# A change to a kernel

A Trainium2 kernel in raw Bass for eight cores. Each change is traced through the code before it is run; then its result is given, and at the end why.

## The inputs

From the reference program:

~~~python
kernel_name = 'mk_decoder_preln_d1_seqx_r8_67efe1'
~~~

The reference program's inputs, by name, type and shape, before any split over the cores:

~~~text
x: float32 [8, 256, 128]
ctx_1024: float32 [8, 256, 128]
mask_SxS2_ff0: float32 [256, 256]
L0_attn_qk_w: float32 [128, 256]
L0_attn_qk_b: float32 [256]
L0_attn_v_w: float32 [128, 128]
L0_attn_cproj_w: float32 [128, 128]
L0_attn_resid_gain: float32 [1, 16, 1, 1]
L0_attn_skip_gain: float32 [1, 16, 1, 1]
L0_attn_centre_gain: float32 [1, 16, 1, 1]
L0_xattn_qkv_base_w: float32 [384, 384]
L0_xattn_qkv_spline_w: float32 [384, 384, 8]
L0_xattn_qkv_scaler: float32 [384, 384]
L0_xattn_out_base_w: float32 [128, 128]
L0_xattn_out_spline_w: float32 [128, 128, 8]
L0_xattn_out_scaler: float32 [128, 128]
L0_ffn_w_gate: int32 [384, 128]
L0_ffn_w_up: int32 [384, 128]
L0_ffn_w_down: int32 [128, 384]
~~~

## The kernel

This version passes the check below. Parts that the changes do not touch are left out, as marked.

~~~python
from contextlib import ExitStack
import numpy as np
import concourse.bass as bass
from concourse import mybir
from concourse.alu_op_type import AluOpType as ALU
ACT = mybir.ActivationFunctionType
F32 = mybir.dt.float32
F32R = mybir.dt.float32r
BF16 = mybir.dt.bfloat16
I32 = mybir.dt.int32
AX = mybir.AxisListType
CORES, S, D, H = 8, 256, 128, 16
P = 128
NT = S // P
HD = D // H
HL = 4
HG = H // HL
ROWS = P // HL
NB = 8
KP = NB + 1
FT = 3
LEAST = -3.0e38
NEG = -1.0e30
EPS = 1e-5
H_GRID = 0.4
SCALE = 1.0 / float(np.sqrt(HD))
RSQRT_MAGIC = float(0x5F3759DF)
CUBIC = 3.0 / 8.0
RSQRT_SCALE = -0.5 * CUBIC**3
PLANE_ORDER = [k + n for k in range(NB // 2) for n in (0, NB // 2)]
STEPS = PLANE_ORDER[:NB // 2] + [NB] + PLANE_ORDER[NB // 2:]
def constants():
# ... lines 33 to 44 left out
    def packed(m):
        halves = (np.ascontiguousarray(m, dtype=np.float32).view(np.uint32) >> 16).astype(np.uint16)
        return halves.view(np.float32)
# ... lines 48 to 54 left out
    def by_tile(a):
        a = np.tile(np.repeat(a, 2, axis=1).T, (H, 1)).reshape(P, NT, 1, P)
        return np.concatenate([a * SCALE, a], axis=2)
# ... lines 58 to 63 left out
COL, COLS, MASKS, ROPE, UNIFORM = constants()
NCOL = COLS.shape[1]
class Event:
    def __init__(self, sem, per=1, unit=1):
        self.sem, self.per, self.unit = sem, per, unit
    def at(self, t, n=None):
        return (t * self.per + (self.per if n is None else n)) * self.unit
def build(nc, a, out):
    with ExitStack() as ctx:
        def sb(name, shape, dt=F32):
            return ctx.enter_context(nc.sbuf_tensor(name, shape, dt))
        def sem(name):
            return ctx.enter_context(nc.semaphore(name))
        def event(name, per=1, unit=1):
            return Event(sem(name), per, unit)
        def await_(eng, ev, t, n=None):
            eng.wait_ge(ev.sem, ev.at(t, n))
        banks = [ctx.enter_context(nc.psum_tensor(f"bank{n}", [P, 512], F32)) for n in range(8)]
# ... lines 82 to 84 left out
        def col(name):
            c = S + P + COL[name]
            return first[:, c:c + 1]
# ... lines 88 to 108 left out
        def kan_w(n, c):
            return spl[:, n, c] if c < NB else base[:, n]
# ... lines 111 to 124 left out
        def warm_up(pe, n, bank, start=True):
            for _ in range(n):
                nc.tensor.matmul(bank[:], idle_in[:, 0:P], idle_in[:], start=start, stop=True, skip_group_check=True)
        class Norm:
            def __init__(self, name, bank_of):
                self.bank_of = bank_of
                self.v = [sb(f"{name}_v{t}", [P, 15]) for t in range(NT)]
                self.xn = [sb(f"{name}_xn{t}", [P, D]) for t in range(NT)]
                self.xt = sb(f"{name}_xt", [P, NT, P])
                self.step = [sem(f"{name}_step{t}") for t in range(NT)]
                self.normed = event(name + "_normed")
                self.turned = event(name + "_turned")
                self.out = event(name + "_out")
            def dve(self, dve, tiles):
                def parts(t):
                    v = self.v[t]
                    return [v[:, 0:6], v[:, 6:8], v[:, 6:7], v[:, 7:8]] + [v[:, n:n + 1] for n in range(8, 15)]
# ... lines 142 to 180 left out
            def pe(self, pe, t):
                await_(pe, self.normed, t)
                nc.tensor.transpose(self.bank_of[t][:, 0:P], self.xn[t][:], ident).then_inc(self.turned.sem, 1)
            def act(self, act, t):
                await_(act, self.turned, t)
                nc.scalar.activation(self.xt[:, t], self.bank_of[t][:, 0:P], ACT.Copy, scale=RSQRT_SCALE).then_inc(self.out.sem, 1)
# ... lines 187 to 219 left out
            def heads_upto(self, u):
                return sum(len(ls) for _, _, ls, _ in self.units[:u])
            def score_bank(self, u):
                return self.score_banks[u % len(self.score_banks)]
            def turn_bank(self, u):
                return self.turn_banks[u % len(self.turn_banks)]
            def keys_of(self, t, g):
                return keys[self.quads.index((t, g)) % len(keys)]
            def pe_products(self, units, begin):
                most = max(len(self.units[u][2]) for u in units)
                for n in range(most):
                    for u in units:
                        t, g, ls, nk = self.units[u]
                        o = self.score_bank(u)[:].rearrange("p (n k) -> p n k", n=len(ls))
                        rows = slice(g * ROWS, (g + 1) * ROWS)
                        last = nc.tensor.matmul(o[:, n, :], self.q[rows, ls[n], t, :], self.k[rows, 0:nk, :].rearrange("p t k -> p (t k)"),
                                                start=(begin and n == 0), stop=True, skip_group_check=True)
                        if n == len(ls) - 1:
                            last.then_inc(self.s_ready.sem, 1)
            def pe_scores_free(self, pe, units):
                t, g, ls, nk = self.units[units[-1]]
                before = units[-1] - len(self.score_banks)
                if before >= 0:
                    pe.wait_ge(self.e_done, self.heads_upto(before + 1))
                await_(pe, self.q_ready, t, ls[-1] + 1)
                await_(pe, self.k_ready, nk - 1)
            def act_exp(self, act, u):
                t, g, ls, nk = self.units[u]
                width = nk * P
                if u >= len(probs):
                    await_(act, self.t_ready, u - len(probs))
                for n, l in enumerate(ls):
                    h = g * HL + l
                    self.act_wait_max(act, u, n)
                    at = slice(n * width, (n + 1) * width)
                    nc.scalar.activation(probs[u % len(probs)][:, at], self.score_bank(u)[:, at], ACT.Exp,
                                         bias=self.row_max[t][:, h:h + 1], scale=self.sign).then_inc(self.e_done, 1)
            def pe_turn(self, pe, u):
                t, g, ls, nk = self.units[u]
                before = u - len(self.turn_banks)
                if before >= 0:
                    self.wait_out(pe, before)
                o = self.turn_bank(u)
                for n in range(len(ls)):
                    pe.wait_ge(self.e_done, self.heads_upto(u) + n + 1)
                    for kt in range(nk):
                        c = (kt * len(ls) + n) * P
                        last = nc.tensor.transpose(o[:, c:c + P], probs[u % len(probs)][:, (n * nk + kt) * P:(n * nk + kt + 1) * P], ident)
                last.then_inc(self.t_ready.sem, 1)
            def out_parts(self, u):
                t, g, ls, nk = self.units[u]
                dst = self.keys_of(t, g)[:, 0:nk, ls[0]:ls[0] + len(ls), :].rearrange("p t l q -> p t (l q)")
                return dst, self.turn_bank(u)[:].rearrange("p (t c) -> p t c", t=nk)
            def wait_keys_free(self, eng, u):
                n = self.quads.index(self.units[u][0:2])
                if n >= len(keys):
                    eng.wait_ge(self.pv.sem, n - len(keys) + 1)
            def dve_out(self, dve, u):
                dst, src = self.out_parts(u)
                self.wait_keys_free(dve, u)
                await_(dve, self.t_ready, u)
                nc.vector.tensor_copy(dst, src).then_inc(self.out_by_dve, 1)
            def act_out(self, act, u):
                dst, src = self.out_parts(u)
                self.wait_keys_free(act, u)
                await_(act, self.t_ready, u)
                nc.scalar.activation(dst, src, ACT.Copy).then_inc(self.out_by_act, 1)
            def wait_out(self, pe, u):
                by_act = len([n for n in self.act_outs if n <= u])
                if u in self.act_outs:
                    pe.wait_ge(self.out_by_act, by_act)
                else:
                    pe.wait_ge(self.out_by_dve, u + 1 - by_act)
# ... lines 293 to 309 left out
            def act_values(self, act, t, half):
                groups = slice(half * 2, half * 2 + 2)
                await_(act, self.pv, t, half * 2 + 2)
                nc.scalar.activation(o_group[t][:, groups].rearrange("p g q -> p (g q)"), self.values_bank[:, half * 2 * P:(half + 1) * 2 * P],
                                     ACT.Copy).then_inc(self.pv_out.sem, 1)
            def pe_turn_out(self, pe, t):
                for half in range(2):
                    await_(pe, self.pv_out, t, half + 1)
                    for g in range(half * 2, half * 2 + 2):
                        last = nc.tensor.transpose(self.out_banks[t][:, g * P:(g + 1) * P], o_group[t][:, g, :], ident)
                last.then_inc(self.o_turned.sem, 1)
            def dve_divide(self, dve, t):
                await_(dve, self.o_turned, t)
                o = self.out_banks[t][:].rearrange("p (h r) -> p h r", h=H)
                nc.vector.reciprocal(rsum[t][:], o[:, :, HD]).then_inc(self.o_rsum.sem, 1)
                await_(dve, self.o_rsum, t)
                nc.vector.tensor_tensor(o_tok[t][:].rearrange("p (h d) -> p h d", h=H), o[:, :, 0:HD],
                                        rsum[t][:].unsqueeze(2).broadcast_to([P, H, HD]), ALU.mult).then_inc(self.o_norm.sem, 1)
            def pe_flip(self, pe, t):
                bank, c = self.flip_places[t]
                await_(pe, self.o_norm, t)
                nc.tensor.transpose(bank[:, c:c + P], o_tok[t][:], ident).then_inc(self.flipped.sem, 1)
            def act_flip_out(self, act, t):
                bank, c = self.flip_places[t]
                await_(act, self.flipped, t)
                nc.scalar.activation(self.o_feat[:, t], bank[:, c:c + P], ACT.Copy).then_inc(self.flipped_out.sem, 1)
        class SelfAttention(Attention):
            def pe_scores(self, pe, *units):
                self.pe_scores_free(pe, units)
                pe.wait_ge(ld["masks"], 16)
                for u in units:
                    t, g, ls, nk = self.units[u]
                    o = self.score_bank(u)[:].rearrange("p (n k) -> p n k", n=len(ls))[:, :, (nk - 1) * P:]
                    nc.tensor.matmul(o, ident_b, causal_b.unsqueeze(1).broadcast_to([P, len(ls), P]),
                                     start=True, stop=False, skip_group_check=True)
                self.pe_products(units, False)
            def dve_max(self, dve, u):
                t, g, ls, nk = self.units[u]
                h = g * HL + ls[0]
                await_(dve, self.s_ready, u)
                nc.vector.tensor_reduce(self.row_max[t][:, h:h + len(ls)], self.score_bank(u)[:].rearrange("p (n k) -> p n k", n=len(ls)),
                                        AX.X, ALU.max, negate=True).then_inc(self.s_max, 1)
            def act_wait_max(self, act, u, n):
                act.wait_ge(self.s_max, u + 1)
        class CrossAttention(Attention):
            def pe_scores(self, pe, *units):
                self.pe_scores_free(pe, units)
                self.pe_products(units, True)
            def dve_max(self, dve, u):
                t, g, ls, nk = self.units[u]
                await_(dve, self.s_ready, u)
                o = self.score_bank(u)[:].rearrange("p (n k) -> p n k", n=len(ls))
                for n, l in enumerate(ls):
                    h = g * HL + l
                    nc.vector.tensor_tensor_reduce(o[:, n, :], o[:, n, :], mask_q[:, t], -1.0, -LEAST, ALU.add, ALU.min,
                                                   self.row_max[t][:, h:h + 1]).then_inc(self.s_max, 1)
            def act_wait_max(self, act, u, n):
                act.wait_ge(self.s_max, self.heads_upto(u + 1))
        class Splines:
            def __init__(self, name, source, ready, groups, squares, temps=None, planes=None):
                self.source, self.ready_in = source, ready
                self.groups, self.per = groups, 4 // groups
                self.squares = squares
                self.u, self.far, self.near = temps or [[sb(f"{name}_{n}{t}", [P, 4, P]) for t in range(NT)] for n in ("u", "far", "near")]
                self.planes = planes or [sb(f"{name}_planes{t}", [P, KP, P]) for t in range(NT)]
                self.folded = event(name + "_folded", groups)
                self.distance = event(name + "_distance", groups)
                self.clipped = event(name + "_clipped", 2 * groups)
                self.squared = event(name + "_squared", 2)
                self.cubed = event(name + "_cubed", 4)
                self.basis = event(name + "_basis", 2)
                self.tanh_out = event(name + "_tanh_out")
                self.silu = event(name + "_silu")
                self.masked = event(name + "_masked", NB)
                self.order = STEPS
            def at(self, n):
                return slice(n * self.per, (n + 1) * self.per)
            def act_tanh(self, act, t):
                act.wait_ge(*self.ready_in(t))
                nc.scalar.activation(self.planes[t][:, NB], self.source(t), ACT.Tanh, scale=0.5).then_inc(self.tanh_out.sem, 1)
            def act_fold(self, act, t, n):
                act.wait_ge(*self.ready_in(t))
                for k in range(4)[self.at(n)]:
                    last = nc.scalar.activation(self.u[t][:, k], self.source(t), ACT.Abs, bias=col(f"fold{k}"), scale=1.0 / H_GRID)
                last.then_inc(self.folded.sem, 1)
            def act_distance(self, act, t, n):
                u = self.u[t][:, self.at(n)]
                await_(act, self.folded, t, n + 1)
                nc.scalar.activation(u, u, ACT.Abs, bias=col("minus2")).then_inc(self.distance.sem, 1)
            def act_clip(self, act, t, n):
                u = self.u[t][:, self.at(n)]
                await_(act, self.distance, t, n + 1)
                for buf, reach in ((self.far, "plus2"), (self.near, "plus1")):
                    nc.scalar.activation(buf[t][:, self.at(n)], u, ACT.Relu, bias=col(reach), scale=-1.0).then_inc(self.clipped.sem, 1)
            def part(self, i):
                return slice(2 * i, 2 * i + 2)
            def act_square(self, act, t, i):
                await_(act, self.clipped, t, 2 * (i * self.groups // 2 + 1))
                for buf, square in zip((self.far, self.near), self.squares(t, i)):
                    last = nc.scalar.activation(square, buf[t][:, self.part(i)], ACT.Square)
                last.then_inc(self.squared.sem, 1)
            def dve_silu(self, dve, t):
                await_(dve, self.tanh_out, t)
                nc.vector.scalar_tensor_tensor(out=self.planes[t][:, NB], in0=self.planes[t][:, NB], scalar=1.0, in1=self.source(t),
                                               op0=ALU.add, op1=ALU.mult).then_inc(self.silu.sem, 1)
            def dve_cubes(self, dve, t, i):
                far, near = self.far[t][:, self.part(i)], self.near[t][:, self.part(i)]
                far2, near2 = self.squares(t, i)
                await_(dve, self.squared, t, i + 1)
                nc.vector.scalar_tensor_tensor(out=far, in0=far2, scalar=1.0 / 6.0, in1=far, op0=ALU.mult, op1=ALU.mult).then_inc(self.cubed.sem, 1)
                nc.vector.scalar_tensor_tensor(out=near2, in0=near2, scalar=4.0 / 6.0, in1=near, op0=ALU.mult, op1=ALU.mult).then_inc(self.cubed.sem, 1)
            def dve_basis(self, dve, t, i):
                far = self.far[t][:, self.part(i)]
                basis, cube = self.squares(t, i)
                await_(dve, self.cubed, t, 2 * i + 2)
                nc.vector.tensor_tensor(basis, far, cube, ALU.subtract).then_inc(self.basis.sem, 1)
            def dve_planes(self, dve, t, i):
                basis, _ = self.squares(t, i)
                await_(dve, self.basis, t, i + 1)
                for n, k in enumerate(range(4)[self.part(i)]):
                    for plane, side in ((k, ALU.is_lt), (k + 4, ALU.is_ge)):
                        nc.vector.scalar_tensor_tensor(out=self.planes[t][:, plane], in0=self.source(t), scalar=H_GRID * (k - 1.5),
                                                       in1=basis[:, n], op0=side, op1=ALU.mult).then_inc(self.masked.sem, 1)
            def pe_wait(self, pe, t, n):
                if self.order[n] == NB:
                    await_(pe, self.silu, t)
                else:
                    await_(pe, self.masked, t, n + 1 - (n > self.order.index(NB)))
        x2_added = event("x2_added")
        norm1 = Norm("norm1", [banks[6], banks[7]])
        norm2 = Norm("norm2", [banks[6], banks[4]])
        norm3 = Norm("norm3", [banks[5], banks[6]])
        all_lanes, lane_pairs = tuple(range(HL)), [(0, 1), (2, 3)]
        def by_lanes(t):
            return [(t, g, ls, NT) for ls in lane_pairs for g in range(HG)]
        self_att = SelfAttention("self", [(0, g, all_lanes, 1) for g in range(HG)] + by_lanes(1),
                                 1.0, [*banks[0:3], banks[6]], banks[3:5], banks[5], [banks[5], banks[3]], [(banks[5], 0), (banks[5], 0)],
                                 (6, 10), (x2_added.sem, 1))
        cross = CrossAttention("cross", by_lanes(0) + by_lanes(1),
                               -1.0, [banks[5], banks[0], *banks[6:8]], banks[3:5], banks[1], [banks[2], banks[0]],
                               [(banks[2], 0), (banks[0], 0)], (2, 3, 6, 7, 10, 11, 14), None)
        cross.values_free = (cross.pv_out.sem, 2)
        def beside(*parts):
            halves = [bank[:].rearrange("p (n k q) -> p n k q", n=2, k=2) for bank in parts]
            return lambda t, i: (halves[i][:, 0], halves[i][:, 1])
        def in_planes(planes):
            return lambda t, i: (planes[t][:, 2 * i:2 * i + 2], planes[t][:, 4 + 2 * i:6 + 2 * i])
        ctx_kan = Splines("ctx_kan", lambda t: ctx_t[:, t * P:(t + 1) * P], lambda t: (ld["ctx"], 16), 1, beside(banks[7], banks[7]))
        x_kan = Splines("x_kan", lambda t: norm2.xt[:, t], lambda t: (norm2.out.sem, t + 1), 2, beside(banks[6], banks[7]))
        out_kan = Splines("out_kan", lambda t: cross.o_feat[:, t], lambda t: (cross.flipped_out.sem, t + 1), 2, in_planes(x_kan.planes),
                          temps=(ctx_kan.u, ctx_kan.far, ctx_kan.near), planes=ctx_kan.planes)
        v_centre = sb("v_centre", [P, NT, D])
        extra_t = sb("extra_t", [P, NT, P])
        q_projected = event("q_projected")
        k_projected = event("k_projected")
        v_done = sem("v_done")
        centre_out = sem("centre_out")
        extra = event("extra")
        extra_out = event("extra_out")
        self_proj = event("self_proj")
        q_bank, k_bank = [banks[3], banks[5]], [banks[4], banks[2]]
        v_bank = banks[7][:].rearrange("p (t n d) -> p t n d", t=NT, n=2)
        extra_bank = banks[5]
        proj_place = [banks[5][:, P:2 * P]] * NT
        qk_sin = sb("qk_sin", [P, NT, 2 * P])
        qk_cos = sb("qk_cos", [P, NT, 2 * P])
        q_roped = sb("q_roped", [P, NT, P])
        kan_done = event("kan_done")
        sin_done = event("sin_done", 2)
        cos_done = event("cos_done", 2)
        rotated = event("rotated", 2)
        roped = event("roped")
        kan_bank = [banks[0], banks[1]]
        rot_bank = [[banks[7], banks[6]], [banks[4], banks[3]]]
        kan_v = [banks[2][:, t * P:(t + 1) * P] for t in range(NT)]
        kan_v_done = event("kan_v_done")
        out_done = event("out_done")
        x3_added = event("x3_added")
        out_place = [banks[2][:, P:2 * P], banks[3][:, 0:P]]
        h = [spl[:, 2, t].rearrange("p (f q) -> p f q", f=FT) for t in range(NT)]
        silu_table = sb("silu_table", [P, 1])
        gate_done = event("gate_done")
        up_done = event("up_done")
        silu_done = event("silu_done")
        h_done = event("h_done")
        down_done = event("down_done")
        y_added = event("y_added")
        stored = event("stored", 1, 16)
        gate_bank, up_bank, down_bank = [banks[4], banks[2]], [banks[1], banks[0]], [banks[7], banks[3]]
        with nc.Block() as block:
            @block.sync
            def _(sp):
                def load_splines(r, k):
                    sp.dma_start(spl[:, r, k::4], a["spline"][:, r, k::4]).then_inc(ld_spl[r][k], 16)
                sp.dma_start(first[:], a["first"]).then_inc(ld["first"], 16)
                sp.dma_start(qk_w[:], a["qk_w"]).then_inc(ld["qk_w"], 16)
                sp.dma_start(ctx_t[:], a["ctx_t"]).then_inc(ld["ctx"], 16)
                sp.dma_start(masks[:], a["masks"]).then_inc(ld["masks"], 16)
                sp.dma_start(scaler[:, 1:3], a["scaler"][:, 1:3]).then_inc(ld["scaler"], 16)
                load_splines(1, 0)
                load_splines(2, 0)
                sp.dma_start(attn_w[:], a["attn_w"]).then_inc(ld["attn"], 16)
                load_splines(1, 1)
                sp.dma_start(uniform[:].rearrange("p t q -> p (t q)"), a["uniform"]).then_inc(ld["uniform"], 16)
                load_splines(2, 1)
                for k in (2, 3):
                    for part in (1, 2):
                        load_splines(part, k)
                sp.dma_start(base[:], a["base"]).then_inc(ld["base"], 16)
                sp.dma_start(scaler[:, 0], a["scaler"][:, 0]).then_inc(ld["scaler_x"], 16)
                for k in range(4):
                    load_splines(0, k)
                sp.dma_start(rope_c[:], a["rope"]).then_inc(ld["rope"], 16)
                sp.dma_start(mask_q[:].rearrange("p t k -> p (t k)"), a["mask_q"]).then_inc(ld["mask_q"], 16)
                sp.dma_start(out_w[:].rearrange("p c o -> p (c o)"), a["out_w"]).then_inc(ld["out"], 16)
                sp.dma_start(ffn_i[:].rearrange("p n f -> p (n f)"), a["ffn"]).then_inc(ld["ffn"], 16)
                for t in range(NT):
                    await_(sp, y_added, t)
                    sp.dma_start(out[t], x[:, t]).then_inc(stored.sem, 16)
                await_(sp, stored, NT - 1)
            @block.gpsimd
            def _(pool):
                for att in (self_att, cross):
                    nc.gpsimd.memset(att.v_aug[:], 0.0).then_inc(ones_set, 1)
                pool.wait_ge(ones_set, 2)
                for att in (self_att, cross):
                    nc.gpsimd.memset(att.v_aug[:, :, :, HD:HD + 1], 1.0).then_inc(ones_set, 1)
                def scale(r, c, dst, done):
                    pool.wait_ge(ld_spl[r][c % 4], 16)
                    nc.gpsimd.tensor_tensor(dst, spl[:, r, c], scaler[:, r], ALU.mult).then_inc(done, 1)
                pool.wait_ge(ld["scaler"], 16)
                for i, c in enumerate(PLANE_ORDER):
                    scale(1, c, kan_w(1, c), ctx_scaled)
                    scale(2, c, spl[:, 2, c], ctx_v_scaled)
                    pool.wait_ge(ctx_scaled, i + 1)
                    pool.wait_ge(ctx_v_scaled, i + 1)
                    nc.gpsimd.tensor_tensor(kan_w(1, c), kan_w(1, c), spl[:, 2, c], ALU.add).then_inc(kan_w_ready[1], 1)
                    if i == 3:
                        pool.wait_ge(ld["base"], 16)
                        nc.gpsimd.tensor_tensor(base[:, 1], base[:, 1], base[:, 2], ALU.add).then_inc(base_summed, 1)
                        pool.wait_ge(base_summed, 1)
                        nc.gpsimd.tensor_scalar(kan_w(1, NB), base[:, 1], 0.5, None, ALU.mult).then_inc(kan_w_ready[1], 1)
                pool.wait_ge(ld["scaler_x"], 16)
                for c in STEPS:
                    if c == NB:
                        nc.gpsimd.tensor_scalar(kan_w(0, NB), base[:, 0], 0.5, None, ALU.mult).then_inc(kan_w_ready[0], 1)
                    else:
                        scale(0, c, kan_w(0, c), kan_w_ready[0])
                pool.wait_ge(ld["out"], 16)
                nc.gpsimd.tensor_scalar(kan_wo[:, NB], out_w[:, NB], 0.5, None, ALU.mult).then_inc(out_w_ready, 1)
                for c in range(2):
                    nc.gpsimd.tensor_tensor(kan_wo[:, c], out_w[:, c], out_w[:, KP], ALU.mult).then_inc(out_w_ready, 1)
                await_(pool, roped, NT - 1)
                pool.wait_ge(cross.q_ready.sem, HL)
                for l in range(HL):
                    nc.gpsimd.tensor_scalar(cross.q[:, l, 1], q_roped[:, 1], col(f"lane{l}"), None, ALU.mult).then_inc(cross.q_ready.sem, 1)
                for c in range(2, NB):
                    nc.gpsimd.tensor_tensor(kan_wo[:, c], out_w[:, c], out_w[:, KP], ALU.mult).then_inc(out_w_ready, 1)
            @block.scalar
            def _(act):
                def k_out():
                    await_(act, k_projected, NT - 1)
                    await_(act, self_att.k_ready, 0)
                    nc.scalar.activation(self_att.k[:, 1], k_bank[1][:, 0:P], ACT.Identity, bias=bias_k).then_inc(self_att.k_ready.sem, 1)
                def values_out():
                    act.wait_ge(ones_set, 4)
                    act.wait_ge(v_done, 1)
                    nc.scalar.activation(self_att.v_aug[:, :, :, 0:HD], v_bank[:, :, 0].rearrange("p t (h d) -> p t h d", d=HD),
                                         ACT.Copy).then_inc(self_att.v_ready.sem, NT)
                def extra_to_sbuf():
                    await_(act, extra, 0)
                    nc.scalar.activation(extra_t[:].rearrange("p t q -> p (t q)"), extra_bank[:, 0:NT * P], ACT.Copy).then_inc(extra_out.sem, 1)
                def q_copies(t):
                    await_(act, roped, t)
                    for l in range(HL):
                        nc.scalar.activation(cross.q[:, l, t], q_roped[:, t], ACT.Copy, scale=col(f"lane{l}")).then_inc(cross.q_ready.sem, 1)
                def v_to_sbuf():
                    await_(act, kan_v_done, NT - 1)
                    for t in range(NT):
                        nc.scalar.activation(cross.v_aug[:, t, :, 0:HD], kan_v[t].rearrange("p (h d) -> p h d", d=HD),
                                             ACT.Copy).then_inc(cross.v_ready.sem, 1)
                def bring_silu():
                    nc.scalar.activation(silu_table[:], col("minus2"), ACT.Silu)
                def gate(t):
                    await_(act, gate_done, t)
                    nc.scalar.activation(h[t].rearrange("p f q -> p (f q)"), gate_bank[t][:, 0:FT * P], ACT.Silu).then_inc(silu_done.sem, 1)
                act.wait_ge(ld["first"], 16)
                ctx_kan.act_fold(act, 0, 0)
                ctx_kan.act_distance(act, 0, 0)
                for t in range(NT):
                    norm1.act(act, t)
                ctx_kan.act_clip(act, 0, 0)
                k_out()
                ctx_kan.act_fold(act, 1, 0)
                self_att.act_exp(act, 0)
                values_out()
                for u in range(1, 4):
                    self_att.act_exp(act, u)
                extra_to_sbuf()
# ... lines 609 to 704 left out
            def _(pe):
                def project(t):
                    pe.wait_ge(ld["qk_w"], 16)
                    await_(pe, norm1.out, t)
                    nc.tensor.matmul(k_bank[t][:, 0:P], qk_w[:, P:2 * P], norm1.xt[:, t], start=True, stop=True).then_inc(k_projected.sem, 1)
                    nc.tensor.matmul(q_bank[t][:, 0:P], qk_w[:, 0:P], norm1.xt[:, t], start=True, stop=True).then_inc(q_projected.sem, 1)
                def values():
                    pe.wait_ge(small_w, 1)
                    for t in range(NT):
                        last = nc.tensor.matmul(v_bank[:, t].rearrange("p n d -> p (n d)"), norm1.xt[:, t], wv2[:].rearrange("p n d -> p (n d)"),
                                                start=True, stop=True)
                    last.then_inc(v_done, 1)
                def extras():
                    pe.wait_ge(ld["uniform"], 16)
                    await_(pe, self_att.q_ready, NT - 1)
                    pe.wait_ge(centre_out, 1)
                    for t in range(NT):
                        o = extra_bank[:, t * P:(t + 1) * P]
                        nc.tensor.matmul(o, wv_skip[:], norm1.xt[:, t], start=True, stop=False)
                        for kt in range(t + 1):
                            last = nc.tensor.matmul(o, v_centre[:, kt, :], uniform[:, kt, t * P:(t + 1) * P],
                                                    start=False, stop=(kt == t))
                    last.then_inc(extra.sem, 1)
                def project_out(t):
                    await_(pe, self_att.flipped_out, t)
                    nc.tensor.matmul(proj_place[t], extra_t[:, t], w_proj, start=True, stop=False)
                    nc.tensor.matmul(proj_place[t], self_att.o_feat[:, t], w_proj, start=False, stop=True).then_inc(self_proj.sem, 1)
                def kan_qk(source, w, t, steps):
                    o = kan_bank[t]
                    for i in steps:
                        c = STEPS[i]
                        source.pe_wait(pe, t, i)
                        pe.wait_ge(kan_w_ready[w], i + 1)
                        for n in range(2):
                            last = nc.tensor.matmul(o[:, n * P:(n + 1) * P], kan_w(w, c)[:, n * D:(n + 1) * D], source.planes[t][:, c],
                                                    start=(source is ctx_kan and i == n == 0), stop=False, skip_group_check=True)
                    if source is x_kan and i == NB:
                        last.then_inc(kan_done.sem, 1)
                def kan_values(source, w, t, steps):
                    for i in steps:
                        c = STEPS[i]
                        source.pe_wait(pe, t, i)
                        pe.wait_ge(kan_w_ready[w], i + 1)
                        last = nc.tensor.matmul(kan_v[t], source.planes[t][:, c], kan_w(w, c)[:, 2 * D:3 * D],
                                                start=(source is ctx_kan and i == t == 0), stop=False, skip_group_check=True)
                    if source is x_kan and i == NB:
                        last.then_inc(kan_v_done.sem, 1)
                def rotate(t, s):
                    pe.wait_ge(ld["rope"], 16)
                    await_(pe, sin_done, t, 2 - s)
                    nc.tensor.matmul(rot_bank[t][s][:, 0:P], rope_rot, qk_sin[:, t, s * P:(s + 1) * P],
                                     start=True, stop=True).then_inc(rotated.sem, 1)
                def output(t, steps):
                    pe.wait_ge(out_w_ready, NB + 1)
                    for i in steps:
                        c = STEPS[i]
                        out_kan.pe_wait(pe, t, i)
                        last = nc.tensor.matmul(out_place[t], out_kan.planes[t][:, c], kan_wo[:, c, :],
                                                start=(i == 0), stop=(i == KP - 1), skip_group_check=True)
                        if i == KP - 1:
                            last.then_inc(out_done.sem, 1)
                def widen(n, t):
                    pe.wait_ge(ffn_ready, 1)
                    await_(pe, norm3.out, t)
                    bank, done = ((gate_bank[t], gate_done), (up_bank[t], up_done))[n]
                    for f in range(FT):
                        last = nc.tensor.matmul(bank[:, f * P:(f + 1) * P], ffn_w[:, n, f * P:(f + 1) * P], norm3.xt[:, t],
                                                start=True, stop=True)
                    last.then_inc(done.sem, 1)
                def down(t):
                    await_(pe, h_done, t)
                    for f in range(FT):
                        last = nc.tensor.matmul(down_bank[t][:, 0:D], h[t][:, f, :], ffn_w[:, 2, f * P:(f + 1) * P],
                                                start=(f == 0), stop=(f == FT - 1))
                    last.then_inc(down_done.sem, 1)
                pe.wait_ge(idle_set, 1)
                warm_up(pe, 14, banks[0])
                pe.wait_ge(ld["first"], 16)
                for t in range(NT):
                    norm1.pe(pe, t)
                warm_up(pe, 2, banks[0])
                for t in range(NT):
                    project(t)
                warm_up(pe, 3, banks[1])
                await_(pe, self_att.k_ready, 1)
                self_att.pe_scores(pe, 0, 1, 2, 3)
                values()
                warm_up(pe, 4, banks[4])
                self_att.pe_turn(pe, 0)
                self_att.pe_turn(pe, 1)
                extras()
                self_att.pe_turn(pe, 2)
                self_att.pe_scores(pe, 4, 5, 6, 7)
                self_att.pe_turn(pe, 3)
                await_(pe, extra_out, 0)
                for g in range(3):
                    self_att.pe_values(pe, 0, g)
                self_att.pe_turn(pe, 4)
                self_att.pe_values(pe, 0, 3)
                self_att.pe_turn(pe, 5)
                self_att.pe_turn_out(pe, 0)
                self_att.pe_scores(pe, 8, 9, 10, 11)
                self_att.pe_turn(pe, 6)
                self_att.pe_flip(pe, 0)
                self_att.pe_turn(pe, 7)
                project_out(0)
                self_att.pe_turn(pe, 8)
                self_att.pe_turn(pe, 9)
                self_att.pe_values(pe, 1, 0)
                self_att.pe_turn(pe, 10)
                self_att.pe_values(pe, 1, 1)
                self_att.pe_turn(pe, 11)
                warm_up(pe, 2, banks[2])
                for g in (2, 3):
                    self_att.pe_values(pe, 1, g)
                kan_qk(ctx_kan, 1, 0, range(0, 4))
                norm2.pe(pe, 0)
                self_att.pe_turn_out(pe, 1)
                kan_qk(ctx_kan, 1, 0, range(5, 9))
                self_att.pe_flip(pe, 1)
                kan_values(ctx_kan, 1, 0, range(0, 4))
                project_out(1)
                kan_values(ctx_kan, 1, 0, range(5, 9))
                kan_qk(ctx_kan, 1, 1, range(0, 4))
                kan_qk(ctx_kan, 1, 1, range(5, 9))
                await_(pe, x2_added, 1)
                norm2.pe(pe, 1)
                kan_qk(x_kan, 0, 0, range(0, 4))
                kan_qk(ctx_kan, 1, 0, [4])
                kan_values(ctx_kan, 1, 0, [4])
                kan_values(ctx_kan, 1, 1, range(0, 4))
                kan_qk(x_kan, 0, 0, range(4, 9))
                for s in (1, 0):
                    rotate(0, s)
                kan_qk(ctx_kan, 1, 1, [4])
                kan_qk(x_kan, 0, 1, range(0, 5))
                kan_values(ctx_kan, 1, 1, range(4, 9))
                kan_qk(x_kan, 0, 1, range(5, 9))
                kan_values(x_kan, 0, 0, range(0, 5))
                rotate(1, 1)
                kan_values(x_kan, 0, 0, range(5, 9))
                pe.wait_ge(ld["mask_q"], 16)
                await_(pe, cos_done, NT - 1)
                cross.pe_scores(pe, 0, 1, 2, 3)
                rotate(1, 0)
                kan_values(x_kan, 0, 1, range(0, 9))
                await_(pe, roped, NT - 1)
                cross.pe_turn(pe, 0)
                cross.pe_turn(pe, 1)
                cross.pe_scores(pe, 4, 5, 6, 7)
                cross.pe_turn(pe, 2)
                cross.pe_turn(pe, 3)
                cross.pe_turn(pe, 4)
                cross.pe_values(pe, 0, 0)
                cross.pe_turn(pe, 5)
                cross.pe_values(pe, 0, 1)
                cross.pe_scores(pe, 8, 9, 10, 11)
                cross.pe_turn(pe, 6)
                cross.pe_turn(pe, 7)
                cross.pe_values(pe, 0, 2)
                cross.pe_turn(pe, 8)
                cross.pe_values(pe, 0, 3)
                cross.pe_turn(pe, 9)
                cross.pe_turn_out(pe, 0)
                cross.pe_scores(pe, 12, 13, 14, 15)
                cross.pe_turn(pe, 10)
                cross.pe_turn(pe, 11)
                cross.pe_flip(pe, 0)
                cross.pe_turn(pe, 12)
                cross.pe_turn(pe, 13)
                cross.pe_values(pe, 1, 0)
                cross.pe_turn(pe, 14)
                cross.pe_values(pe, 1, 1)
                cross.pe_turn(pe, 15)
                cross.pe_values(pe, 1, 2)
                cross.pe_values(pe, 1, 3)
                output(0, range(0, 4))
                warm_up(pe, 1, banks[7])
                cross.pe_turn_out(pe, 1)
                warm_up(pe, 2, banks[7])
                cross.pe_flip(pe, 1)
                for i in range(4, KP):
                    output(0, range(i, i + 1))
                    warm_up(pe, 2, banks[7])
                for i in range(KP):
                    output(1, range(i, i + 1))
                    warm_up(pe, 2, banks[7])
                warm_up(pe, 8, banks[7])
                for t in range(NT):
                    await_(pe, x3_added, t)
                    norm3.pe(pe, t)
                warm_up(pe, 2, banks[7])
                for n in range(2):
                    for t in range(NT):
                        widen(n, t)
                for t in range(NT):
                    down(t)
            @block.vector
            def _(dve):
                def value_weights():
                    dve.wait_ge(ld["attn"], 16)
                    for n, dst in ((0, wv2[:, 0]), (1, wv2[:, 1]), (2, wv_skip[:])):
                        last = nc.vector.tensor_tensor(dst.rearrange("p (h d) -> p h d", d=HD), vw.rearrange("p (h d) -> p h d", d=HD),
                                                       gains[:, n, :].unsqueeze(2).broadcast_to([P, H, HD]), ALU.mult)
                    last.then_inc(small_w, 1)
                def k_out():
                    await_(dve, k_projected, 0)
                    nc.vector.tensor_scalar(self_att.k[:, 0], k_bank[0][:, 0:P], bias_k, None, ALU.add).then_inc(self_att.k_ready.sem, 1)
                def q_copies(t):
                    await_(dve, q_projected, t)
                    for l in range(HL):
                        nc.vector.tensor_scalar(self_att.q[:, l, t], q_bank[t][:, 0:P], bias_q, col(f"scaled_lane{l}"),
                                                ALU.add, ALU.mult).then_inc(self_att.q_ready.sem, 1)
                def centre():
                    await_(dve, self_att.v_ready, NT - 1)
                    nc.vector.tensor_copy(v_centre[:], v_bank[:, :, 1]).then_inc(centre_out, 1)
                def residual(t, done, place, added):
                    await_(dve, done, t)
                    nc.vector.tensor_tensor(x[:, t], x[:, t], place, ALU.add).then_inc(added.sem, 1)
                    await_(dve, added, t)
                def rope_sides(t, s):
                    at = slice(s * P, (s + 1) * P)
                    dve.wait_ge(ld["rope"], 16)
                    await_(dve, kan_done, t)
                    nc.vector.tensor_tensor(qk_sin[:, t, at], kan_bank[t][:, at], sin[:, t, at], ALU.mult).then_inc(sin_done.sem, 1)
                    nc.vector.tensor_tensor(qk_cos[:, t, at], kan_bank[t][:, at], cos[:, t, at], ALU.mult).then_inc(cos_done.sem, 1)
                def rope_sum(t, s, dst, done):
                    await_(dve, rotated, t, 2 - s)
                    await_(dve, cos_done, t, 2 - s)
                    nc.vector.tensor_tensor(dst, rot_bank[t][s][:, 0:P], qk_cos[:, t, s * P:(s + 1) * P], ALU.add).then_inc(done.sem, 1)
                def gated(t):
                    await_(dve, silu_done, t)
                    await_(dve, up_done, t)
                    nc.vector.tensor_tensor(h[t].rearrange("p f q -> p (f q)"), h[t].rearrange("p f q -> p (f q)"), up_bank[t][:, 0:FT * P],
                                            ALU.mult).then_inc(h_done.sem, 1)
                nc.vector.memset(idle_in[:], 0.0).then_inc(idle_set, 1)
                dve.wait_ge(ld["first"], 16)
                norm1.dve(dve, range(NT))
                k_out()
                q_copies(0)
                value_weights()
                for u in range(4):
                    self_att.dve_max(dve, u)
                q_copies(1)
                self_att.dve_out(dve, 0)
                centre()
                self_att.dve_out(dve, 1)
                self_att.dve_out(dve, 2)
                self_att.dve_max(dve, 4)
                self_att.dve_out(dve, 3)
                for u in range(5, 8):
                    self_att.dve_max(dve, u)
                ctx_kan.dve_cubes(dve, 0, 0)
                self_att.dve_out(dve, 4)
                ctx_kan.dve_basis(dve, 0, 0)
                ctx_kan.dve_planes(dve, 0, 0)
                self_att.dve_out(dve, 5)
                self_att.dve_divide(dve, 0)
                self_att.dve_max(dve, 8)
                self_att.dve_max(dve, 9)
                self_att.dve_out(dve, 7)
                self_att.dve_max(dve, 10)
                residual(0, self_proj, proj_place[0], x2_added)
                self_att.dve_max(dve, 11)
                self_att.dve_out(dve, 8)
                ctx_kan.dve_cubes(dve, 0, 1)
                self_att.dve_out(dve, 9)
                ctx_kan.dve_basis(dve, 0, 1)
                ctx_kan.dve_planes(dve, 0, 1)
                self_att.dve_out(dve, 11)
                norm2.dve(dve, [0])
                ctx_kan.dve_cubes(dve, 1, 0)
                ctx_kan.dve_basis(dve, 1, 0)
                self_att.dve_divide(dve, 1)
                ctx_kan.dve_planes(dve, 1, 0)
                residual(1, self_proj, proj_place[1], x2_added)
                norm2.dve(dve, [1])
                ctx_kan.dve_cubes(dve, 1, 1)
                ctx_kan.dve_basis(dve, 1, 1)
                ctx_kan.dve_planes(dve, 1, 1)
                for i in range(2):
                    x_kan.dve_cubes(dve, 0, i)
                    x_kan.dve_basis(dve, 0, i)
                    x_kan.dve_planes(dve, 0, i)
                    ctx_kan.dve_silu(dve, i)
                x_kan.dve_silu(dve, 0)
                x_kan.dve_cubes(dve, 1, 0)
                x_kan.dve_basis(dve, 1, 0)
                x_kan.dve_planes(dve, 1, 0)
                x_kan.dve_silu(dve, 1)
                x_kan.dve_cubes(dve, 1, 1)
                x_kan.dve_basis(dve, 1, 1)
                x_kan.dve_planes(dve, 1, 1)
                for s in (1, 0):
                    rope_sides(0, s)
                rope_sum(0, 1, cross.k[:, 0], cross.k_ready)
                rope_sum(0, 0, q_roped[:, 0], roped)
                rope_sides(1, 1)
                rope_sum(1, 1, cross.k[:, 1], cross.k_ready)
                rope_sides(1, 0)
                dve.wait_ge(ld["mask_q"], 16)
                cross.dve_max(dve, 0)
                rope_sum(1, 0, q_roped[:, 1], roped)
                for u in range(1, 4):
                    cross.dve_max(dve, u)
                for first_unit in (0, 4, 8):
                    cross.dve_out(dve, first_unit)
                    cross.dve_out(dve, first_unit + 1)
                    for u in range(first_unit + 4, first_unit + 6):
                        cross.dve_max(dve, u)
                    if first_unit == 8:
                        cross.dve_divide(dve, 0)
                    for u in range(first_unit + 6, first_unit + 8):
                        cross.dve_max(dve, u)
                for u in (12, 13, 15):
                    cross.dve_out(dve, u)
                dve.wait_ge(ld["ffn"], 16)
                nc.vector.tensor_scalar(ffn_w[:], ffn_i[:], float(np.float32(1.0 / 127.0)), None, ALU.mult).then_inc(ffn_ready, 1)
                out_kan.dve_cubes(dve, 0, 0)
                out_kan.dve_basis(dve, 0, 0)
                out_kan.dve_planes(dve, 0, 0)
                cross.dve_divide(dve, 1)
                out_kan.dve_cubes(dve, 0, 1)
                out_kan.dve_basis(dve, 0, 1)
                out_kan.dve_planes(dve, 0, 1)
                out_kan.dve_silu(dve, 0)
                out_kan.dve_cubes(dve, 1, 0)
                out_kan.dve_basis(dve, 1, 0)
                out_kan.dve_planes(dve, 1, 0)
                residual(0, out_done, out_place[0], x3_added)
                out_kan.dve_cubes(dve, 1, 1)
                out_kan.dve_basis(dve, 1, 1)
                out_kan.dve_planes(dve, 1, 1)
                out_kan.dve_silu(dve, 1)
                residual(1, out_done, out_place[1], x3_added)
                norm3.dve(dve, range(NT))
                for t in range(NT):
                    gated(t)
                for t in range(NT):
                    residual(t, down_done, down_bank[t][:, 0:D], y_added)
def laid_out(inputs, core):
    i = {n: np.asarray(v) for n, v in inputs.items()}
    def heads(w):
        return w.reshape(H, 3, HD, *w.shape[1:]).swapaxes(0, 1).reshape(w.shape)
    def tiles(m):
        return m.reshape(NT, P, -1).transpose(1, 0, 2).reshape(P, -1)
    def pieces(w):
        w = np.moveaxis(w, 0, -1)
        return np.moveaxis(w.reshape(-1, P, *w.shape[1:]), 0, 1)
    x = i["x"][core]
    gains = [np.tile(i[f"L0_attn_{n}_gain"].reshape(1, H), (P, 1)) for n in ("resid", "centre", "skip")]
    spline = pieces(heads(i["L0_xattn_qkv_spline_w"]))
    out_w = np.concatenate([np.moveaxis(i["L0_xattn_out_spline_w"], 0, -1), i["L0_xattn_out_base_w"].T[:, None, :],
                            i["L0_xattn_out_scaler"].T[:, None, :]], axis=1)
    mask = i["mask_SxS2_ff0"]
    w_down = i["L0_ffn_w_down"].T.reshape(FT, P, D).transpose(1, 0, 2).reshape(P, FT * P)
    arrays = {
        "first": np.concatenate([tiles(x), np.eye(P, dtype=np.float32), COLS, i["L0_attn_qk_b"].reshape(2, P).T], axis=1),
        "qk_w": i["L0_attn_qk_w"], "masks": MASKS,
        "attn_w": np.concatenate([i["L0_attn_v_w"], i["L0_attn_cproj_w"], *gains], axis=1),
        "uniform": UNIFORM, "ctx_t": i["ctx_1024"][core].T, "rope": ROPE,
        "scaler": pieces(heads(i["L0_xattn_qkv_scaler"])),
        "base": pieces(heads(i["L0_xattn_qkv_base_w"])),
        "spline": spline,
        "mask_q": tiles(mask),
        "out_w": out_w.reshape(P, -1),
        "ffn": np.concatenate([i["L0_ffn_w_gate"].T, i["L0_ffn_w_up"].T, w_down], axis=1),
    }
    return {n: np.ascontiguousarray(v) for n, v in arrays.items()}
def kernel(**inputs):
    import concourse.bacc as bacc
    from concourse.bass_utils import run_bass_kernel_spmd
    arrays = [laid_out(inputs, core) for core in range(CORES)]
    nc = bacc.Bacc("TRN2", target_bir_lowering=False, num_devices=1)
    aps = {n: nc.dram_tensor(f"in_{n}", v.shape, mybir.dt.from_np(v.dtype), kind="ExternalInput").ap() for n, v in arrays[0].items()}
    out = nc.dram_tensor("out_tokens", (NT, P, D), F32, kind="ExternalOutput").ap()
    build(nc, aps, out)
    r = run_bass_kernel_spmd(nc, [{f"in_{n}": v for n, v in m.items()} for m in arrays], core_ids=list(range(CORES)))
    return np.stack([r.results[core]["out_tokens"].reshape(S, D) for core in range(CORES)])
~~~

## The check

Each version is built for the chip and then run in the instruction-level simulator with its race detector on. The run must end, and the outputs must be finite and agree with the reference within bounds. A version can fail by a data race, a semaphore race, a deadlock, NaN or inf, wrong values, a read of memory that it has not written, or a refusal by the build. The simulator fills memory that was never written with NaN and refuses most reads of bytes that still belong to an earlier tile.

## Change 1, to the kernel above

~~~diff
--- before.py
+++ after.py
@@ -480,7 +480,7 @@
         rotated = event("rotated", 2)
         roped = event("roped")
         kan_bank = [banks[0], banks[1]]
-        rot_bank = [[banks[7], banks[6]], [banks[4], banks[3]]]
+        rot_bank = [[banks[5], banks[3]], [banks[4], banks[7]]]
         kan_v = [banks[2][:, t * P:(t + 1) * P] for t in range(NT)]
         kan_v_done = event("kan_v_done")
         out_done = event("out_done")
@@ -834,22 +834,23 @@
                 kan_values(ctx_kan, 1, 0, [4])
                 kan_values(ctx_kan, 1, 1, range(0, 4))
                 kan_qk(x_kan, 0, 0, range(4, 9))
+                kan_qk(ctx_kan, 1, 1, [4])
+                kan_values(ctx_kan, 1, 1, range(4, 9))
+                kan_qk(x_kan, 0, 1, range(0, 5))
+                kan_values(x_kan, 0, 0, range(0, 5))
                 for s in (1, 0):
                     rotate(0, s)
-                kan_qk(ctx_kan, 1, 1, [4])
-                kan_qk(x_kan, 0, 1, range(0, 5))
-                kan_values(ctx_kan, 1, 1, range(4, 9))
                 kan_qk(x_kan, 0, 1, range(5, 9))
-                kan_values(x_kan, 0, 0, range(0, 5))
+                kan_values(x_kan, 0, 0, range(5, 9))
                 rotate(1, 1)
-                kan_values(x_kan, 0, 0, range(5, 9))
                 pe.wait_ge(ld["mask_q"], 16)
                 await_(pe, cos_done, NT - 1)
                 cross.pe_scores(pe, 0, 1, 2, 3)
+                kan_values(x_kan, 0, 1, range(0, 5))
                 rotate(1, 0)
-                kan_values(x_kan, 0, 1, range(0, 9))
                 await_(pe, roped, NT - 1)
                 cross.pe_turn(pe, 0)
+                kan_values(x_kan, 0, 1, range(5, 9))
                 cross.pe_turn(pe, 1)
                 cross.pe_scores(pe, 4, 5, 6, 7)
                 cross.pe_turn(pe, 2)
@@ -992,11 +993,11 @@
                 x_kan.dve_basis(dve, 1, 0)
                 x_kan.dve_planes(dve, 1, 0)
                 x_kan.dve_silu(dve, 1)
+                for s in (1, 0):
+                    rope_sides(0, s)
                 x_kan.dve_cubes(dve, 1, 1)
                 x_kan.dve_basis(dve, 1, 1)
                 x_kan.dve_planes(dve, 1, 1)
-                for s in (1, 0):
-                    rope_sides(0, s)
                 rope_sum(0, 1, cross.k[:, 0], cross.k_ready)
                 rope_sum(0, 0, q_roped[:, 0], roped)
                 rope_sides(1, 1)
~~~

### Trace

1. Hunks.
 - Hunk 1: `rot_bank[t][s]` becomes (0,0)→bank 5, (0,1)→bank 3, (1,0)→bank 4, (1,1)→bank 7. It was 7, 6, 4, 3.
 - Hunk 2: on PE, `rotate(0, ·)` moves behind ctx step 4, the ctx values 4..8, x tile 1 steps 0..4 and x values tile 0 steps 0..4. `rotate(1, 1)` follows the values of tile 0. The tile 1 values split into 0..4, before `rotate(1, 0)`, and 5..8, after `cross.pe_turn(pe, 0)`.
 - Hunk 3: on DVE, `rope_sides(0, 1)` and `rope_sides(0, 0)` move ahead of x_kan's cubes, basis and planes (1,1).

2. Does the earlier `rope_sides(0, s)` block DVE? It waits for `kan_done` ≥ 1, which comes from `kan_qk(x_kan, 0, 0, range(4, 9))`, where i ends at 8. That call needs `masked` ≥ 8 and `silu` ≥ 1, both issued earlier on DVE. The PE calls before it need both ctx planes, ctx `silu` 1 and norm2 tile 1, also earlier on DVE. `kan_w_ready[0]` comes from Pool before its `roped` wait. No cycle forms.

3. PE up to `rotate(0, 1)`: STEPS is [0,4,1,5,8,2,6,3,7]. For tile 1, steps 0..3 need `masked` 9..12 from planes(1,0), and step 4 needs `silu` 2. All are issued before the moved rope_sides. The rotates need `sin_done` 1 and 2. None needs planes(1,1), so the later `rope_sum(0, 1)` (`rotated` ≥ 1) and `rope_sum(0, 0)` (≥ 2) are reached.

4. Tile 1: PE steps 5..8 need `masked` up to 16, giving `kan_done` 2. `rope_sides(1, 1)` raises `sin_done` to 3, `rotate(1, 1)` gives `rotated` 3, and `rope_sum(1, 1)` waits for 3. `rope_sides(1, 0)` then brings `cos_done` to 4. PE issues the scores, DVE's `dve_max(0)` gets `s_ready` 1, and `rotate(1, 0)` gives `rotated` 4 for `rope_sum(1, 0)`. The order closes with `roped` 2.

5. Bank 3, written by `rotate(0, 1)`: could an old reader be alive? Self `turn_out(1)` used it, and `dve_divide(1)` raised `o_norm`, on which `pe_flip(1)` waited. The next writer is `cross.pe_turn(0)`, whereas `rope_sum(0, 1)` feeds `k_ready`, which the scores await up to 2. Ordered on both sides.

6. Bank 5, written by `rotate(0, 0)`: the last read is `residual(1, self_proj, ...)`, and PE ran `await_(pe, x2_added, 1)`. The flip copy was awaited in `project_out(1)`. Unit 0 of the scores overwrites bank 5 with start=True; the reader `rope_sum(0, 0)` raises `roped` on completion, ACT's `q_copies(0)` waits for it, and the scores wait for `q_ready`. That chain covers the read.

7. Bank 7, written by `rotate(1, 1)`: x_kan's i=1 squares sit there. ACT writes them and DVE's cubes, basis and planes (1,1) use them. PE has awaited `masked` 16 in the preceding tile 1 steps 5..8, so every such access is complete. Unit 3's scores follow `k_ready` 2, raised by `rope_sum(1, 1)`, the bank's reader. Moving `rotate(0, ·)` off banks 6 and 7 matters, since squares of tile 1 may still live there; 3 and 5 avoid that.

8. Bank 4, `rotate(1, 0)`: norm2 tile 1 was read by ACT into `xt`, before any tile 1 plane existed. `pe_turn(1)` comes after `await_(pe, roped, NT - 1)`. Bank 6, unit 2, has only squares, closed by `masked`.

9. Do the `rope_sides(0, s)` reads of bank 0 meet a PE write? In the meantime PE writes banks 1, 2, 3 and 5, then 7. Bank 0 waits for unit 1, after `cos_done` 4. Clear.

10. Accumulation: tile 0 and tile 1 values share bank 2, with start=True only at ctx i==t==0, long before. The zero region is one bank, so starts in 3, 5, 7 and 4 clear nothing there. Splitting tile 1 at 5 keeps each step once: 0..4, 5..8. The increment at i == NB occurs once per tile.

11. `kan_v_done` 2 now arrives after `cross.pe_turn(pe, 0)`, which waits for `e_done` 1 and 2. ACT's `v_to_sbuf` waits for `kan_v_done` 2. Were it issued before `act_exp(0)`, PE and ACT would lock. ACT's cross order is in lines 609 to 704, left out, so this is not decided by print. PE's first need of the values is `cross.pe_values(0, 0)`, after turn 4, so an ACT order with exp first has room. `pe_turn(0)` itself uses bank 3 and does not touch bank 2.

12. Weighing: all printed counts and bank handovers close. The riskiest new access is `rotate(1, 1)` into bank 7, closed by `masked` 16 in `pe_wait`; the residual risk is the unseen ACT order of step 11, a deadlock. The forecast is a pass.

Verdict before the run: it passes the check (chance of passing: 82 in 100).

### Result

The version passed the check.

## Why change 1 passed

A near version failed with a data race:

~~~text
PsumBankConflict: PSUM bank conflict (core 0): PE WRITE(bank7) and the earlier Activation WRITE(bank7) both use PSUM bank 7, partitions 0-31, and nothing orders them: the earlier instruction is Activation instruction #101 and engine PE is only synchronized with Activation instructions through #94.
Prior Instruction I-383 : ACT Activation out=[dt.float32@bank7_set+256:[[512, 128], [1, 256]]] in=[dt.float32@x_kan_near1_set+256:[[512, 128], [1, 256]], 0, 1, 0] func=ActivationFunctionType.Square  update:S[x_kan_squared]++1
[cut]
~~~

From that version to this one:

~~~diff
--- before.py
+++ after.py
@@ -481,5 +481,5 @@
         roped = event("roped")
         kan_bank = [banks[0], banks[1]]
-        rot_bank = [[banks[7], banks[6]], [banks[4], banks[3]]]
+        rot_bank = [[banks[5], banks[3]], [banks[4], banks[7]]]
         kan_v = [banks[2][:, t * P:(t + 1) * P] for t in range(NT)]
         kan_v_done = event("kan_v_done")
~~~

The easiest place to break was the bank that a moved `rotate` writes. `x_kan` uses `beside(banks[6], banks[7])`: the squares of each tile's first half lie in bank 6 and those of its second half in bank 7, and ACT's Square writes them for both tiles. In this version `rotate(0, 1)` and `rotate(0, 0)` write `banks[3]` and `banks[5]`, which hold no squares. Of the four rotates only `rotate(1, 1)` writes bank 7, and it is issued after `kan_qk(x_kan, 0, 1, range(5, 9))`. Its `pe_wait` reaches `masked` 16, which DVE raises only after waiting on `basis`, `cubed` and `squared`. That orders PE behind the last Square in bank 7.

The near version kept `rot_bank = [[banks[7], banks[6]], [banks[4], banks[3]]]`. There `rotate(0, 0)` writes bank 7 when PE has waited only for tile 1's first half (`masked` 12) and `silu`. The message names exactly this kind of pair: a PE WRITE to bank7 against the Activation Square reading `x_kan_near1_set+256`, tile 1's second half, with PE synchronized only through #94 and the Square at #101. The PE instruction is cut from the message, but the two versions differ only in `rot_bank`, and `rotate(0, 0)` is the only rotate that writes bank 7 in the near version. The rule, two engines on one bank and quadrant must be ordered, is in the message and in the Trainium skill's PSUM page.

On a chip. No chip run of this version is shown, and a pass in the simulator leaves that open.

The trace in hindsight. The forecast was right. Step 7 decided it: it placed tile 1's squares in bank 7, closed `rotate(1, 1)` with `masked` 16, and said why `rotate(0, 0)` had to leave bank 7. The near version's message confirms this.

Step 7 is false about bank 6: tile 1's squares there are those of its first half, and the `masked` 12 that PE awaits before the moved `rotate(0, 1)` already closes them.

Step 8 is false in "Bank 6, unit 2, has only squares": norm2 tile 0 transposes into bank 6 as well, through `Norm("norm2", [banks[6], banks[4]])`. The order still holds, since that use precedes every x_kan square.

Step 11 rested on left-out ACT lines. The pass settles its deadlock doubt: `v_to_sbuf` does not block `act_exp` there. The counts in steps 2 to 4 and 10 recount correctly.

To carry over. When matmuls are moved ahead of another engine's work, recheck which semaphore count PE has reached before each moved PSUM write, and whether that count covers the last writer and reader of the same bank, including scratch squares of the next tile.
